# A change to a kernel

A Trainium2 kernel in raw Bass. Each change is traced through the code before it is run; then its result is given, and at the end why.

## The inputs

From the reference program:

~~~python
kernel_name = 'mk_adaln_attn_ffn_d1_seqx_r8_682e4a'
~~~

The reference program's inputs, by name, type and shape:

~~~text
x: float32 [4, 256, 256]
fside_BxSxS_0: float32 [4, 256, 256]
cond_512: float32 [4, 64]
L0_cond_w: float32 [256]
L0_cond_u: float32 [256]
L0_attn_w_qkv: float32 [768, 256]
L0_attn_b_qkv: float32 [768]
L0_attn_w_out: float32 [256, 256]
L0_attn_b_out: float32 [256]
L0_cond2_w: float32 [256]
L0_cond2_u: float32 [256]
L0_ffn_W_up: float32 [1024, 256]
L0_ffn_W_gate: float32 [1024, 256]
L0_ffn_W_down: float32 [256, 1024]
~~~

## The kernel

This version passes the check below. Parts that the changes do not touch are left out, as marked.

~~~python
from contextlib import ExitStack
import concourse.bass as bass
from concourse import mybir
from concourse.alu_op_type import AluOpType as ALU
ACT = mybir.ActivationFunctionType
AX = mybir.AxisListType
F32 = mybir.dt.float32
F16 = mybir.dt.float16
BF16 = mybir.dt.bfloat16
P = 128
B, T, C = 4, 256, 256
TD = 64
H, HD = 16, 16
E = 1024
CT = C // P
QT = T // P
ET = E // P
EG = 2
NG = ET // EG
CW = CT * T
HP = H // 2
NJ = HP // CT
NT = 6
RING = 3
HI_ACT = (0, 2, 3, 5)
LO_POOL = (1, 3)
SOFTMAX_SCALE = HD ** -0.5
CLAMP = 30.0
DEN_MIN = 1e-8
QUANT_EPS = 1e-8
X_SCALE = 16.0
ROUND = 1.5 * 2 ** 23
MASKED = -1e30
STACK = 64
ROW_MAX = STACK - 1
HALF_ONES = 0x3C003C00
V_W, V_U, V_BQ, V_BK, V_BO, V_COLS = 0, 4, 8, 10, 12, 14
def build(nc, x_d, k_d, cond_d, vec_d, bv_d, wqkv_d, wo_d, wup_d, wgate_d, wdown_d, out_d):
    with ExitStack() as ctx:
        def sb(name, shape, dt=F32):
            return ctx.enter_context(nc.sbuf_tensor(name, shape, dt))
        def sem(name):
            return ctx.enter_context(nc.semaphore(name))
# ... lines 44 to 52 left out
        identity = sb("identity", [P, P])
# ... lines 54 to 75 left out
        wkv2 = sb("wkv2", [P, B, CW])
        halves = sb("halves", [P, 2, 2, CT, T], F16)
        stack = sb("stack", [P, 2, HP, T], F16)
        v_sb = sb("v_sb", [P, QT, H, HD])
        v_hi = sb("v_hi", [P, QT, H, HD + 1], F16)
        v_lo = sb("v_lo", [P, QT, H, HD], F16)
        row_max = sb("row_max", [P, QT, H])
        neg_max = sb("neg_max", [H, T], F16)
        probs = sb("probs", [P, RING, 2 * 512])
        probs_hi = sb("probs_hi", [P, NT, 2 * 512], F16)
        probs_lo = sb("probs_lo", [P, NT, 2 * 512], F16)
        row_rec = sb("row_rec", [P, QT, H])
        heads = sb("heads", [P, QT, H, HD])
        heads_t = sb("heads_t", [P, CT, T])
        sig_x1 = sb("sig_x1", [P, CW])
        x2_hi = sb("x2_hi", [P, CT, T], F16)
# ... lines 92 to 102 left out
        wide = [ctx.enter_context(nc.psum_tensor(f"wide{i}", [P, 2, 512], F32)) for i in range(2)]
        attn_ps = ctx.enter_context(nc.psum_tensor("attn_ps", [P, QT, 512], F32))
        acc_ps = ctx.enter_context(nc.psum_tensor("acc_ps", [P, CT, T], F32))
        turn_ps = ctx.enter_context(nc.psum_tensor("turn_ps", [P, CT, T], F32))
        k_in0, k_in, x_in0, x_in, small_in, bv_in, wqkv_in, wo_in = (
            sem(n) for n in ("k_in0", "k_in", "x_in0", "x_in", "small_in", "bv_in", "wqkv_in", "wo_in"))
        w_in = [sem(f"w_in{i}") for i in range(3)]
        blank, zeros_q, ident_made, masks_made, v_ones = (
            sem(n) for n in ("blank", "zeros_q", "ident_made", "masks_made", "v_ones"))
        tsum_done, tf_done, half_done, expw_done, decayw_done, decay_done, gain_done, sigx_done = (
            sem(n) for n in ("tsum_done", "tf_done", "half_done", "expw_done", "decayw_done",
                             "decay_done", "gain_done", "sigx_done"))
# ... lines 115 to 124 left out
        recn_done = [sem(f"recn_done{c}") for c in range(2)]
        numsig_done, wkv1_done, wkv2_done = (sem(n) for n in ("numsig_done", "wkv1_done", "wkv2_done"))
        qk_done, hi_done, lo_done = ([sem(f"{n}_{side}") for side in "qk"] for n in ("proj_done", "hi_done", "lo_done"))
        v_proj_done, v_done, stack_free, stack_in, max_row_in = (
            sem(n) for n in ("v_proj_done", "v_done", "stack_free", "stack_in", "max_row_in"))
        score_done, max_done, max_turned, neg_done, score_t_done, prob_done, av_done = (
            sem(n) for n in ("score_done", "max_done", "max_turned", "neg_done", "score_t_done",
                             "prob_done", "av_done"))
        vsum_done, vhi_done, probhi_dve, problo_dve, problo_pool, expt_done, tfsum_done = (
            sem(n) for n in ("vsum_done", "vhi_done", "probhi_dve", "problo_dve", "problo_pool",
                             "expt_done", "tfsum_done"))
        rowrec_done, heads_done, heads_turned, heads_t_done, proj_done, x1_done = (
            sem(n) for n in ("rowrec_done", "heads_done", "heads_turned", "heads_t_done",
                             "proj_done", "x1_done"))
        sigx1_done, x2_done, x2hi_done, x2lo_done = (
            sem(n) for n in ("sigx1_done", "x2_done", "x2hi_done", "x2lo_done"))
        abs_done, abs_total, scale_done, inv_done, scaled_done, round_done, tern_done = (
# ... lines 142 to 145 left out
        ug_done, hid_done, hidhi_done, hidlo_done, down_done, y_done, y_out_in = (
            sem(n) for n in ("ug_done", "hid_done", "hidhi_done", "hidlo_done",
                             "down_done", "y_done", "y_out_in"))
        HI_DVE = tuple(j for j in range(NT) if j not in HI_ACT)
        LO_DVE = tuple(j for j in range(NT) if j not in LO_POOL)
        def upto(tiles, b, j):
            return len(tiles) * b + tiles.index(j) + 1
        def after_first(b):
            return not isinstance(b, int) or b > 0
        def high_ready(engine, b, j):
            if j in HI_ACT:
                engine.wait_ge(prob_done, NT * b + j + 1)
            else:
                engine.wait_ge(probhi_dve, upto(HI_DVE, b, j))
        def low_ready(engine, b, j):
            if j in LO_POOL:
                engine.wait_ge(problo_pool, upto(LO_POOL, b, j))
            else:
                engine.wait_ge(problo_dve, upto(LO_DVE, b, j))
        SPREAD = ((0, 0), (1, 0), (0, 1))
        def flat(ap):
            return ap.rearrange("p a b -> p (a b)")
        block = ctx.enter_context(nc.Block())
        @block.sync
        def _(sp):
            sp.dma_start(k_t[:, 0], k_d[:, 0]).then_inc(k_in0, 16)
            sp.dma_start(vec[:, :], vec_d).then_inc(small_in, 16)
            sp.dma_start(cond_b[:, :, :], cond_d.partition_broadcast(P)).then_inc(small_in, 16)
            sp.dma_start(x_t[:, 0], x_d[:, 0]).then_inc(x_in0, 16)
            sp.dma_start(wqkv[:, :, :], wqkv_d).then_inc(wqkv_in, 16)
            sp.dma_start(bv_b[:, :], bv_d.partition_broadcast(P)).then_inc(bv_in, 16)
            sp.dma_start(k_t[:, 1:B], k_d[:, 1:B]).then_inc(k_in, 16)
            sp.dma_start(x_t[:, 1:B], x_d[:, 1:B]).then_inc(x_in, 16)
            for i, w_d in enumerate((wup_d, wgate_d, wdown_d)):
                sp.dma_start(w_raw[i][:, :], w_d).then_inc(w_in[i], 16)
            sp.dma_start(wo[:, :, :], wo_d).then_inc(wo_in, 16)
            sp.wait_ge(zeros_q, 1)
            with sp.Fori(1, B + 1) as batch:
                sp.wait_ge(stack_free, batch)
                for side in (1, 0):
                    sp.wait_ge(hi_done[side], batch)
                    for r, parts in enumerate(SPREAD):
                        if parts[side] == 0:
                            sp.dma_start(stack[r::4, side, :, :], halves[:, side, 0, :, :]).then_inc(stack_in, 16)
                for side in (1, 0):
                    sp.wait_ge(lo_done[side], batch)
                    for r, parts in enumerate(SPREAD):
                        if parts[side] == 1:
                            sp.dma_start(stack[r::4, side, :, :], halves[:, side, 1, :, :]).then_inc(stack_in, 16)
                sp.wait_ge(neg_done, batch)
                sp.dma_start(stack[ROW_MAX::STACK, 0, :, :], neg_max[:, :]).then_inc(max_row_in, 16)
            for b in range(B):
                sp.wait_ge(y_done, b + 1)
                sp.dma_start(out_d[:, b], x_t[:, b]).then_inc(y_out_in, 16)
            sp.wait_ge(y_out_in, 16 * B)
        @block.gpsimd
        def _(pool):
            def scan_input(b):
                nc.gpsimd.tensor_tensor(ek[:, 0, :], ek[:, 1, :], flat(k_t[:, b]), ALU.mult).then_inc(ekv_done, 1)
            def low_values(b):
                pool.wait_ge(vhi_done, b + 1)
                nc.gpsimd.tensor_tensor(v_lo[:, :, :, :], v_sb[:, :, :, :], v_hi[:, :, :, 0:HD],
                                        ALU.subtract).then_inc(v_done, 1)
            def differences(b, c):
                e = extra[:, c]
                nc.gpsimd.tensor_tensor(e[:, 1, :], e[:, 1, :], ek[:, 1, :], ALU.subtract).then_inc(dif_done, 1)
            def extra_products(b, c):
                e = extra[:, c]
                pool.wait_ge(dif_done, 2 * b + c + 1)
                nc.gpsimd.tensor_tensor(e[:, 0, :], e[:, 1, :], flat(k_t[:, b]), ALU.mult).then_inc(extra_done, 1)
            def add_extra(c, b):
                pool.wait_ge(extra_done, 2 * b + 1 + c)
                pool.wait_ge(fwd_done[c], 4 * b + 4)
                nc.gpsimd.tensor_tensor(fwd[c][:, :, :], fwd[c][:, :, :], extra[:, c],
                                        ALU.add).then_inc(fwd_extra[c], 1)
            def sums(c, b):
                pool.wait_ge(fwd_extra[c], b + 1)
                pool.wait_ge(bwd_done[c], 4 * b + 4)
                nc.gpsimd.tensor_tensor(bwd[c][:, :, :], bwd[c][:, :, :], fwd[c][:, :, :],
                                        ALU.add).then_inc(sum_done[c], 1)
            def gate_first(b):
                pool.wait_ge(sigx_done, min(b, 1) + 1)
                pool.wait_ge(sum_done[0], b + 1)
                nc.gpsimd.tensor_tensor(bwd[0][:, 0, :], bwd[0][:, 0, :], sig_x[:, b],
                                        ALU.mult).then_inc(numsig_done, 1)
            def low_hidden(b, g):
                pool.wait_ge(hidhi_done, NG * b + g + 1)
                nc.gpsimd.tensor_tensor(hid_lo[:, g % 2], hid[:, g % 2], hid_hi[:, g % 2],
                                        ALU.subtract).then_inc(hidlo_done, 1)
            def low_probs(b, j):
                high_ready(pool, b, j)
                nc.gpsimd.tensor_tensor(probs_lo[:, j, :], probs[:, j % RING, :], probs_hi[:, j, :],
                                        ALU.subtract).then_inc(problo_pool, 1)
            nc.gpsimd.memset(identity[:, :], 0.0).then_inc(blank, 1)
            nc.gpsimd.memset(mask_qk[:, :], 0.0).then_inc(blank, 1)
            nc.gpsimd.memset(mask_kq[:, :], 0.0).then_inc(blank, 1)
            nc.gpsimd.memset(ones[:, :], 1.0).then_inc(ident_made, 1)
            nc.gpsimd.memset(stack[:, 0].bitcast(mybir.dt.uint32), 0).then_inc(zeros_q, 1)
            nc.gpsimd.memset(stack[:, 1].bitcast(mybir.dt.uint32), HALF_ONES).then_inc(stack_free, 1)
            nc.gpsimd.memset(v_hi[:, :, :, HD:HD + 1], 1.0).then_inc(v_ones, 1)
            pool.wait_ge(ex_exp, 1)
            differences(0, 0)
            extra_products(0, 0)
# ... lines 249 to 262 left out
            for b in range(B):
# ... lines 264 to 274 left out
                if more:
                    differences(b + 1, 1)
                    extra_products(b + 1, 1)
                low_values(b)
                if b:
                    for g in range(NG):
                        low_hidden(b - 1, g)
                if not b:
                    gate_first(b + 1)
                for j in LO_POOL:
                    low_probs(b, j)
                if more:
                    add_extra(1, b + 1)
                    sums(1, b + 1)
        @block.scalar
        def _(act):
            def exp_wkv(b, first=False):
                act.wait_ge(z_done, 5 if first else 10)
                if not first:
                    act.wait_ge(bwd_done[1], 4 * b)
                    act.wait_ge(fwd_extra[1], b)
                nc.scalar.activation(ek[:, 1, :], flat(z_k[:, 0 if first else b - 1]), ACT.Exp)
                nc.scalar.activation(extra[:, :, 1, :], z_u[:, 0 if first else b - 1].rearrange("p w c t -> p w (c t)"),
                                     ACT.Exp).then_inc(ex_exp, 1)
            def first_reciprocal(c, b):
                act.wait_ge(den_done[c], b + 1)
                nc.scalar.activation(rec[c][:, :], bwd[c][:, 1, :], ACT.Ln).then_inc(log_done[c], 1)
                act.wait_ge(log_done[c], b + 1)
                nc.scalar.activation(rec[c][:, :], rec[c][:, :], ACT.Exp, scale=-1.0).then_inc(rec_done[c], 1)
# ... lines 304 to 312 left out
            def silu_up(b, e):
                act.wait_ge(ug_done, ET * b + e + 1)
                nc.scalar.activation(silu[:, e % 2], attn_ps[:, e % 2, 0:T], ACT.Silu,
                                     scale=up_scale[:, 0:1]).then_inc(silu_done, 1)
# ... lines 317 to 321 left out
            def minus_maxima(b):
                act.wait_ge(max_turned, b + 1)
                nc.scalar.activation(neg_max[:, :], turn_ps[0:H, 0, :], ACT.Copy, scale=-1.0).then_inc(neg_done, 1)
            def exp_probs(b, j):
                act.wait_ge(score_t_done, NT * b + j + 1)
                if j in HI_ACT:
                    nc.scalar.activation(probs_hi[:, j, :], flat(wide[j % 2][:, :, :]), ACT.Exp, scale=SOFTMAX_SCALE)
                if j >= RING:
                    low_ready(act, b, j - RING)
                nc.scalar.activation(probs[:, j % RING, :], flat(wide[j % 2][:, :, :]), ACT.Exp,
                                     scale=SOFTMAX_SCALE).then_inc(prob_done, 1)
            def turned_heads(b):
                act.wait_ge(heads_turned, b + 1)
                nc.scalar.activation(heads_t[:, :, :], turn_ps[:, :, :], ACT.Copy).then_inc(heads_t_done, 1)
            def sigmoid_x1(b):
                act.wait_ge(x1_done, 2 * b + 2)
                nc.scalar.activation(sig_x1[:, :], flat(x_t[:, b]), ACT.Exp, scale=-1.0).then_inc(negx1_exp, 1)
                act.wait_ge(negx1_exp, b + 1)
                nc.scalar.activation(sig_x1[:, :], sig_x1[:, :], ACT.Ln, bias=1.0).then_inc(x1_log, 1)
                act.wait_ge(x1_log, b + 1)
                nc.scalar.activation(sig_x1[:, :], sig_x1[:, :], ACT.Exp, scale=-1.0).then_inc(sigx1_done, 1)
# ... lines 343 to 350 left out
            def log_and_exp():
                nc.scalar.preload_act_table_set("natural_log_exp_and_others")
# ... lines 353 to 370 left out
            def scale_weights(i):
                act.wait_ge(inv_done, 1)
                nc.scalar.activation(w_raw[i][:, :], w_raw[i][:, :], ACT.Copy,
                                     scale=w_inv[:, i:i + 1], bias=ROUND).then_inc(scaled_done, 1)
            def step(b, ffn=True, more=True):
                if ffn:
                    if more:
                        exp_wkv(b + 1)
                    turned_heads(b - 1)
                    first_reciprocal(1, b)
                    sigmoid_x1(b - 1)
                    if more:
                        first_reciprocal(0, b + 1)
                    nc.scalar.preload_act_table(ACT.Silu)
                    for e in range(3):
                        silu_up(b - 1, e)
                    high_hidden(b - 1, 0)
                minus_maxima(b)
                if ffn:
                    for e in range(3, ET):
                        silu_up(b - 1, e)
                        if e % EG == 0:
                            high_hidden(b - 1, e // EG - 1)
                    high_hidden(b - 1, NG - 1)
                    log_and_exp()
                for j in range(NT):
                    if not ffn and j == 0:
                        scale_weights(0)
                        scale_weights(1)
                    if not ffn and j == 2:
                        scale_weights(2)
                    exp_probs(b, j)
                    if not ffn and j == 0:
                        first_reciprocal(0, b + 1)
                    if more and j == (3 if ffn else 5):
                        high_halves(b + 1, 1)
                if more:
                    high_halves(b + 1, 0)
# ... lines 409 to 413 left out
            with act.Fori(1, B - 1) as b:
                step(b)
            step(B - 1, more=False)
            turned_heads(B - 1)
            sigmoid_x1(B - 1)
            nc.scalar.preload_act_table(ACT.Silu)
            for e in range(ET):
                silu_up(B - 1, e)
        @block.vector
        def _(dve):
# ... lines 424 to 434 left out
            def exponents(lo, hi):
                nc.vector.tensor_scalar(z_k[:, 0:hi - lo], k_t[:, lo:hi], CLAMP, None, ALU.min).then_inc(z_done, 1)
                for c in range(2):
                    for ct in range(CT):
                        u = vec[:, V_U + 2 * c + ct:V_U + 2 * c + ct + 1]
                        nc.vector.tensor_scalar(z_u[:, 0:hi - lo, c, ct, :], k_t[:, lo:hi, ct, :],
                                                u, CLAMP, ALU.add, ALU.min).then_inc(z_done, 1)
            def scan_input(b):
                dve.wait_ge(ex_exp, b + 1)
                nc.vector.tensor_tensor(ek[:, 0, :], ek[:, 1, :], flat(k_t[:, b]), ALU.mult).then_inc(ekv_done, 1)
            def scans(c, b, backward, parts=(1, 0)):
                dve.wait_ge(ex_exp, b + 1)
                if c == 1 and backward and after_first(b):
                    dve.wait_ge(wkv2_done, b)
                for half in parts:
                    if half == 0:
                        dve.wait_ge(ekv_done, b + 1)
                    for ct in range(CT):
                        scan(c, b, half, ct, backward)
            def sums(c, b):
                dve.wait_ge(fwd_extra[c], b + 1)
                dve.wait_ge(bwd_done[c], 4 * b + 4)
                nc.vector.tensor_tensor(bwd[c][:, :, :], bwd[c][:, :, :], fwd[c][:, :, :],
                                        ALU.add).then_inc(sum_done[c], 1)
            def bound_denominator(c, b):
                dve.wait_ge(sum_done[c], b + 1)
                nc.vector.tensor_scalar(bwd[c][:, 1, :], bwd[c][:, 1, :], DEN_MIN, None,
                                        ALU.max).then_inc(den_done[c], 1)
# ... lines 463 to 480 left out
            def low_halves(b, side):
# ... lines 482 to 485 left out
                for ct in range(CT):
                    lo = nc.vector.scalar_tensor_tensor(
                        halves[:, side, 1, ct, :], bank[:, ct, :], vec[:, bias + ct:bias + ct + 1],
                        halves[:, side, 0, ct, :], ALU.add, ALU.subtract)
                lo.then_inc(lo_done[side], 1)
            def values(b):
                dve.wait_ge(v_proj_done, b + 1)
                bias = bv_b[:, :].rearrange("p (h d) -> p h d", h=H)
                for kt in range(QT):
                    src = wide[1][:, 0, kt * C:(kt + 1) * C].rearrange("p (h d) -> p h d", h=H)
                    nc.vector.tensor_tensor(v_sb[:, kt], src, bias, ALU.add).then_inc(vsum_done, 1)
                dve.wait_ge(vsum_done, 2 * b + 2)
                if after_first(b):
                    dve.wait_ge(av_done, b)
                    dve.wait_ge(v_done, b)
                nc.vector.tensor_copy(v_hi[:, :, :, 0:HD], v_sb[:, :, :, :]).then_inc(vhi_done, 1)
            def maxima(b, j):
                if j == 0 and after_first(b):
                    dve.wait_ge(max_turned, b)
                dve.wait_ge(score_done, NT * b + j + 1)
                if j < 2:
                    qt, pair0, per = 0, 4 * j, 4
                else:
                    qt, pair0, per = 1, 2 * (j - 2), 2
                out = row_max[:, qt, :].rearrange("p (a q) -> p a q", a=2)[:, :, pair0:pair0 + per]
                src = wide[j % 2][:, :, :].rearrange("p a (q k) -> p a q k", q=per)
                nc.vector.tensor_reduce(out, src, AX.X, ALU.max).then_inc(max_done, 1)
            def high_probs(b, j):
                dve.wait_ge(prob_done, NT * b + j + 1)
                nc.vector.tensor_copy(probs_hi[:, j, :], probs[:, j % RING, :]).then_inc(probhi_dve, 1)
            def low_probs(b, j):
                high_ready(dve, b, j)
                nc.vector.tensor_tensor(probs_lo[:, j, :], probs[:, j % RING, :], probs_hi[:, j, :],
                                        ALU.subtract).then_inc(problo_dve, 1)
            def normalize(b):
                dve.wait_ge(av_done, b + 1)
                got = attn_ps[:, :, 0:H * (HD + 1)].rearrange("p q (h e) -> p q h e", h=H)
                nc.vector.reciprocal(row_rec[:, :, :], got[:, :, :, HD]).then_inc(rowrec_done, 1)
                dve.wait_ge(rowrec_done, b + 1)
                nc.vector.tensor_tensor(heads[:, :, :, :], got[:, :, :, 0:HD],
                                        row_rec[:, :, :].unsqueeze(3).broadcast_to([P, QT, H, HD]),
                                        ALU.mult).then_inc(heads_done, 1)
            def residual(b):
                dve.wait_ge(proj_done, b + 1)
                for ct in range(CT):
                    nc.vector.scalar_tensor_tensor(x_t[:, b, ct, :], acc_ps[:, ct, :],
                                                   vec[:, V_BO + ct:V_BO + ct + 1], x_t[:, b, ct, :],
                                                   ALU.add, ALU.add).then_inc(x1_done, 1)
# ... lines 534 to 587 left out
            dve.wait_ge(x_in0, 16)
            dve.wait_ge(ex_exp, 1)
            exponents(1, B)
            values(0)
            for j in range(NT):
                maxima(0, j)
            dve.wait_ge(abs_total, 1)
# ... lines 595 to 605 left out
            def round_weights(i):
                dve.wait_ge(scaled_done, i + 1)
                nc.vector.tensor_scalar(w_tern[i][:, :], w_raw[i][:, :], -ROUND, 1.0,
                                        ALU.add, ALU.min).then_inc(round_done, 1)
                dve.wait_ge(round_done, i + 1)
                nc.vector.tensor_scalar(w_tern[i][:, :], w_tern[i][:, :], -1.0, None, ALU.max).then_inc(tern_done, 1)
            def step(b, ffn=True, more=True):
                if ffn:
                    normalize(b - 1)
                    values(b)
                    bound_denominator(1, b)
                if more:
                    scans(0, b + 1, False)
                    scans(0, b + 1, True)
                if ffn:
                    residual(b - 1)
                    maxima(b, 0)
                    maxima(b, 1)
                    if more:
                        bound_denominator(0, b + 1)
                    ffn_input(b - 1)
                    maxima(b, 2)
                    maxima(b, 3)
                    gate(b - 1, 0)
                    maxima(b, 4)
                    gate(b - 1, 1)
                    maxima(b, 5)
                    gate(b - 1, 2)
                    for stage in range(3):
                        if more:
                            divide(0, b + 1, (stage,))
                        gate(b - 1, stage + 3)
                    divide(1, b, (0, 1))
                    gate(b - 1, 6)
                    gate(b - 1, 7)
                    divide(1, b, (2,))
                else:
                    divide(1, b)
                    sums(0, b + 1)
                    bound_denominator(0, b + 1)
                for j in range(NT):
                    if j in HI_DVE:
                        high_probs(b, j)
                    if j in LO_DVE:
                        low_probs(b, j)
                    if not ffn and j in (0, 2, 3):
                        round_weights(max(j - 1, 0))
                    if j == 0 and ffn:
                        finish(b - 1)
                    if j == 1 and not ffn:
                        divide(0, b + 1)
                    if j == 1 and more:
                        scans(1, b + 1, False)
                    if j == 2 and more:
                        scans(1, b + 1, True)
                    if j == 4 and more and ffn:
                        low_halves(b + 1, 1)
                if not ffn:
                    low_halves(b + 1, 1)
                if more:
                    low_halves(b + 1, 0)
# ... lines 667 to 686 left out
        def _(pe):
# ... lines 688 to 702 left out
            def values(b):
                if after_first(b):
                    pe.wait_ge(prob_done, NT * b)
                for kt in range(QT):
                    for dt in range(CT):
                        mm = nc.tensor.matmul(wide[1][:, 0, kt * C:(kt + 1) * C], wkv1[:, dt, kt * P:(kt + 1) * P],
                                              wqkv[:, dt, 2 * C:3 * C], start=(kt == 0 and dt == 0),
                                              stop=(dt == CT - 1), skip_group_check=True)
                mm.then_inc(v_proj_done, 1)
            def keep_busy(n, bank=attn_ps[:, 1, :]):
                for _ in range(n):
                    nc.tensor.matmul(bank, identity_b[:, :],
                                     mask_kq[:, :].unsqueeze(1).broadcast_to([P, 4, P]), start=True, stop=True)
# ... lines 716 to 743 left out
            def rows(side, a, pair, n, lo, hi):
                return stack[STACK * a:STACK * a + n, side, pair, lo:hi]
            def scores(b, j):
                if j == 0:
                    pe.wait_ge(stack_in, 32 * len(SPREAD) * (b + 1))
                if j == 1:
                    pe.wait_ge(vsum_done, 2 * (b + 1))
                if j >= 2:
                    pe.wait_ge(max_done, NT * b + j - 1)
                pair0, per, width = (4 * j, 4, P) if j < 2 else (2 * (j - 2), 2, T)
                q0 = 0 if j < 2 else P
                tile = wide[j % 2][:, :, :].rearrange("p a (q k) -> p a q k", q=per)
                for a in range(2):
                    nc.tensor.matmul(tile[:, a, :, width - P:width], identity_b[:, :],
                                     mask_qk[:, :].unsqueeze(1).broadcast_to([P, per, P]),
                                     start=True, stop=False, skip_group_check=True)
                for i in range(per):
                    for a in range(2):
                        mm = nc.tensor.matmul(tile[:, a, i, :], rows(0, a, pair0 + i, ROW_MAX, q0, q0 + P),
                                              rows(1, a, pair0 + i, ROW_MAX, 0, width),
                                              start=False, stop=True, skip_group_check=True)
                mm.then_inc(score_done, 1)
# ... lines 766 to 771 left out
            def score_t(b, j):
# ... lines 773 to 782 left out
                for i in range(per):
                    for a in range(2):
                        mm = nc.tensor.matmul(tile[:, a, i, :],
                                              rows(1, a, pair0 + i, STACK, k0, k0 + P),
                                              rows(0, a, pair0 + i, STACK, T - width, T),
                                              start=False, stop=True, skip_group_check=True)
                mm.then_inc(score_t_done, 1)
            def weigh(b, j):
                if j == 0:
                    pe.wait_ge(v_done, b + 1)
                    if after_first(b):
                        pe.wait_ge(hid_done, ET * b)
                high_ready(pe, b, j)
                low_ready(pe, b, j)
                pair0, per = (2 * j, 2) if j < 4 else (4 * (j - 4), 4)
                kt = 0 if j < 4 else 1
                hi, lo = (t[:, j, :].rearrange("p (a s q) -> p a s q", a=2, s=per)
                          for t in (probs_hi, probs_lo))
                for i in range(2 * per):
                    h = 2 * pair0 + i
                    for qt in ((0, 1) if j < 4 else (1,)):
                        q0 = qt * P if j < 4 else 0
                        at = h * (HD + 1)
                        for p, v, n in ((hi, v_hi, HD + 1), (hi, v_lo, HD), (lo, v_hi, HD + 1)):
                            mm = nc.tensor.matmul(attn_ps[:, qt, at:at + n], p[:, i % 2, i // 2, q0:q0 + P],
                                                  v[:, kt, h, :], start=(j == 0 and h == 0 and p is hi and v is v_hi),
                                                  stop=(p is lo and (qt == 0 or j >= 4)), skip_group_check=True)
                if j == NT - 4:
                    mm.then_inc(stack_free, 1)
                if j == NT - 1:
                    mm.then_inc(av_done, 1)
            def turn_heads(b):
                pe.wait_ge(heads_done, b + 1)
                pe.wait_ge(neg_done, b + 1)
                for qt in range(QT):
                    for ct in range(CT):
                        src = heads[:, qt, ct * 8:(ct + 1) * 8, :].rearrange("p h d -> p (h d)")
                        mm = nc.tensor.transpose(turn_ps[:, ct, qt * P:(qt + 1) * P], src, identity[:, :])
                mm.then_inc(heads_turned, 1)
            def project(b):
                pe.wait_ge(heads_t_done, b + 1)
                for et in range(CT):
                    for dt in range(CT):
                        mm = nc.tensor.matmul(acc_ps[:, et, :], wo[:, dt, et * P:(et + 1) * P], heads_t[:, dt, :],
                                              start=(et == 0 and dt == 0), stop=(dt == CT - 1),
                                              skip_group_check=True)
                mm.then_inc(proj_done, 1)
# ... lines 830 to 843 left out
            keep_busy(0)
            pe.wait_ge(abs_done, 3)
            nc.tensor.matmul(acc_ps[:, 0, 0:3], ones[:, :], abs_sum[:, :], start=True, stop=True).then_inc(abs_total, 1)
            pe.wait_ge(v_ones, 1)
            def step(b, ffn=True, more=True):
                if ffn:
                    turn_heads(b - 1)
                    keep_busy(4)
                    project(b - 1)
                    for j in range(4):
                        scores(b, j)
                    keep_busy(3)
                    up_gate(b - 1, 0)
                    scores(b, 4)
                    up_gate(b - 1, 1)
                    scores(b, 5)
                    up_gate(b - 1, 2)
                    turn_maxima(b)
                    for e in range(3, ET):
                        up_gate(b - 1, e)
                        if e in (5, 7):
                            down(b - 1, e // EG - 2)
                score_t(b, 0)
                score_t(b, 1)
                if ffn:
                    down(b - 1, 2)
                    down(b - 1, 3)
                score_t(b, 2)
                if more and ffn:
                    queries_or_keys(b + 1, 1)
                score_t(b, 3)
                weigh(b, 0)
                score_t(b, 4)
                weigh(b, 1)
                score_t(b, 5)
                if not ffn:
                    queries_or_keys(b + 1, 1)
                if more:
                    queries_or_keys(b + 1, 0)
                weigh(b, 2)
                weigh(b, 3)
                weigh(b, 4)
                weigh(b, 5)
                if more:
                    values(b + 1)
# ... lines 889 to 891 left out
            with pe.Fori(1, B - 1) as b:
                step(b)
            step(B - 1, more=False)
            keep_busy(5, wide[1][:, 1, :])
            turn_heads(B - 1)
            keep_busy(4)
            project(B - 1)
            keep_busy(12)
            for e in range(ET):
# ... lines 901 to 905 left out
def kernel(x, fside_BxSxS_0, cond_512, L0_cond_w, L0_cond_u, L0_attn_w_qkv, L0_attn_b_qkv, L0_attn_w_out,
# ... lines 907 to 910 left out
    def tiles_first(a):
        a = np.asarray(a)
        return np.ascontiguousarray(a.reshape(a.shape[0] // P, P, -1).transpose(1, 0, 2))
    def tokens(a):
        return np.ascontiguousarray(np.asarray(a).reshape(B, T, CT, P).transpose(3, 0, 2, 1))
    ct, a, i, j = np.meshgrid(np.arange(CT), np.arange(2), np.arange(HD), np.arange(NJ), indexing="ij")
    order = ((2 * CT * j + 2 * ct + a) * HD + i).reshape(-1)
    order = np.concatenate([order, C + order, 2 * C + np.arange(C)])
    bias = np.asarray(L0_attn_b_qkv)[order].reshape(3, C)
    vectors = np.stack([np.asarray(v) for v in (L0_cond_w, L0_cond2_w, L0_cond_u, L0_cond2_u,
                                                bias[0], bias[1], L0_attn_b_out)])
    arrays = {
        "x_d": tokens(x),
        "k_d": tokens(fside_BxSxS_0),
        "cond_d": np.ascontiguousarray(np.asarray(cond_512)),
        "vec_d": np.ascontiguousarray(vectors.reshape(V_COLS, P).T),
        "bv_d": np.ascontiguousarray(bias[2]),
        "wqkv_d": tiles_first(np.asarray(L0_attn_w_qkv)[order].T),
        "wo_d": tiles_first(np.asarray(L0_attn_w_out).T),
        "wup_d": tiles_first(np.asarray(L0_ffn_W_up).T).reshape(P, -1),
        "wgate_d": tiles_first(np.asarray(L0_ffn_W_gate).T).reshape(P, -1),
        "wdown_d": tiles_first(np.asarray(L0_ffn_W_down).T).reshape(P, -1),
    }
    nc = bacc.Bacc("TRN2", target_bir_lowering=False, num_devices=1)
    aps = [nc.dram_tensor(n, a.shape, mybir.dt.from_np(a.dtype), kind="ExternalInput").ap()
           for n, a in arrays.items()]
    out = nc.dram_tensor("out_d", (P, B, CT, T), F32, kind="ExternalOutput").ap()
# ... lines 938 to 942 left out
~~~

## The check

Each version is built for the chip and then run in the instruction-level simulator with its race detector on. The run must end, and the outputs must be finite and agree with the reference within bounds. A version can fail by a data race, a semaphore race, a deadlock, NaN or inf, wrong values, a read of memory that it has not written, or a refusal by the build. The simulator fills memory that was never written with NaN and refuses most reads of bytes that still belong to an earlier tile.

## Change 1, to the kernel above

~~~diff
--- before.py
+++ after.py
@@ -21,9 +21,7 @@
 HP = H // 2
 NJ = HP // CT
 NT = 6
-RING = 3
-HI_ACT = (0, 2, 3, 5)
-LO_POOL = (1, 3)
+PAIR = 2 * HD
 SOFTMAX_SCALE = HD ** -0.5
 CLAMP = 30.0
 DEN_MIN = 1e-8
@@ -76,16 +74,12 @@
         wkv2 = sb("wkv2", [P, B, CW])
         halves = sb("halves", [P, 2, 2, CT, T], F16)
         stack = sb("stack", [P, 2, HP, T], F16)
-        v_sb = sb("v_sb", [P, QT, H, HD])
-        v_hi = sb("v_hi", [P, QT, H, HD + 1], F16)
-        v_lo = sb("v_lo", [P, QT, H, HD], F16)
+        v_pad = sb("v_pad", [P, QT, PAIR * H + HD])
+        ones_pad = sb("ones_pad", [P, PAIR + HD])
         row_max = sb("row_max", [P, QT, H])
         neg_max = sb("neg_max", [H, T], F16)
-        probs = sb("probs", [P, RING, 2 * 512])
-        probs_hi = sb("probs_hi", [P, NT, 2 * 512], F16)
-        probs_lo = sb("probs_lo", [P, NT, 2 * 512], F16)
-        row_rec = sb("row_rec", [P, QT, H])
-        heads = sb("heads", [P, QT, H, HD])
+        probs = sb("probs", [P, NT, 2 * 512])
+        row_rec = sb("row_rec", [P, CW])
         heads_t = sb("heads_t", [P, CT, T])
         sig_x1 = sb("sig_x1", [P, CW])
         x2_hi = sb("x2_hi", [P, CT, T], F16)
@@ -107,8 +101,8 @@
         k_in0, k_in, x_in0, x_in, small_in, bv_in, wqkv_in, wo_in = (
             sem(n) for n in ("k_in0", "k_in", "x_in0", "x_in", "small_in", "bv_in", "wqkv_in", "wo_in"))
         w_in = [sem(f"w_in{i}") for i in range(3)]
-        blank, zeros_q, ident_made, masks_made, v_ones = (
-            sem(n) for n in ("blank", "zeros_q", "ident_made", "masks_made", "v_ones"))
+        blank, zeros_q, ident_made, masks_made, v_zeros, v_ones = (
+            sem(n) for n in ("blank", "zeros_q", "ident_made", "masks_made", "v_zeros", "v_ones"))
         tsum_done, tf_done, half_done, expw_done, decayw_done, decay_done, gain_done, sigx_done = (
             sem(n) for n in ("tsum_done", "tf_done", "half_done", "expw_done", "decayw_done",
                              "decay_done", "gain_done", "sigx_done"))
@@ -125,17 +119,14 @@
         recn_done = [sem(f"recn_done{c}") for c in range(2)]
         numsig_done, wkv1_done, wkv2_done = (sem(n) for n in ("numsig_done", "wkv1_done", "wkv2_done"))
         qk_done, hi_done, lo_done = ([sem(f"{n}_{side}") for side in "qk"] for n in ("proj_done", "hi_done", "lo_done"))
-        v_proj_done, v_done, stack_free, stack_in, max_row_in = (
-            sem(n) for n in ("v_proj_done", "v_done", "stack_free", "stack_in", "max_row_in"))
+        v_proj_done, stack_free, stack_in, max_row_in = (
+            sem(n) for n in ("v_proj_done", "stack_free", "stack_in", "max_row_in"))
         score_done, max_done, max_turned, neg_done, score_t_done, prob_done, av_done = (
             sem(n) for n in ("score_done", "max_done", "max_turned", "neg_done", "score_t_done",
                              "prob_done", "av_done"))
-        vsum_done, vhi_done, probhi_dve, problo_dve, problo_pool, expt_done, tfsum_done = (
-            sem(n) for n in ("vsum_done", "vhi_done", "probhi_dve", "problo_dve", "problo_pool",
-                             "expt_done", "tfsum_done"))
-        rowrec_done, heads_done, heads_turned, heads_t_done, proj_done, x1_done = (
-            sem(n) for n in ("rowrec_done", "heads_done", "heads_turned", "heads_t_done",
-                             "proj_done", "x1_done"))
+        vsum_done, expt_done, tfsum_done = (sem(n) for n in ("vsum_done", "expt_done", "tfsum_done"))
+        rowlog_done, rowrec_done, heads_t_done, proj_done, x1_done = (
+            sem(n) for n in ("rowlog_done", "rowrec_done", "heads_t_done", "proj_done", "x1_done"))
         sigx1_done, x2_done, x2hi_done, x2lo_done = (
             sem(n) for n in ("sigx1_done", "x2_done", "x2hi_done", "x2lo_done"))
         abs_done, abs_total, scale_done, inv_done, scaled_done, round_done, tern_done = (
@@ -146,22 +137,8 @@
         ug_done, hid_done, hidhi_done, hidlo_done, down_done, y_done, y_out_in = (
             sem(n) for n in ("ug_done", "hid_done", "hidhi_done", "hidlo_done",
                              "down_done", "y_done", "y_out_in"))
-        HI_DVE = tuple(j for j in range(NT) if j not in HI_ACT)
-        LO_DVE = tuple(j for j in range(NT) if j not in LO_POOL)
-        def upto(tiles, b, j):
-            return len(tiles) * b + tiles.index(j) + 1
         def after_first(b):
             return not isinstance(b, int) or b > 0
-        def high_ready(engine, b, j):
-            if j in HI_ACT:
-                engine.wait_ge(prob_done, NT * b + j + 1)
-            else:
-                engine.wait_ge(probhi_dve, upto(HI_DVE, b, j))
-        def low_ready(engine, b, j):
-            if j in LO_POOL:
-                engine.wait_ge(problo_pool, upto(LO_POOL, b, j))
-            else:
-                engine.wait_ge(problo_dve, upto(LO_DVE, b, j))
         SPREAD = ((0, 0), (1, 0), (0, 1))
         def flat(ap):
             return ap.rearrange("p a b -> p (a b)")
@@ -202,10 +179,6 @@
         def _(pool):
             def scan_input(b):
                 nc.gpsimd.tensor_tensor(ek[:, 0, :], ek[:, 1, :], flat(k_t[:, b]), ALU.mult).then_inc(ekv_done, 1)
-            def low_values(b):
-                pool.wait_ge(vhi_done, b + 1)
-                nc.gpsimd.tensor_tensor(v_lo[:, :, :, :], v_sb[:, :, :, :], v_hi[:, :, :, 0:HD],
-                                        ALU.subtract).then_inc(v_done, 1)
             def differences(b, c):
                 e = extra[:, c]
                 nc.gpsimd.tensor_tensor(e[:, 1, :], e[:, 1, :], ek[:, 1, :], ALU.subtract).then_inc(dif_done, 1)
@@ -232,17 +205,16 @@
                 pool.wait_ge(hidhi_done, NG * b + g + 1)
                 nc.gpsimd.tensor_tensor(hid_lo[:, g % 2], hid[:, g % 2], hid_hi[:, g % 2],
                                         ALU.subtract).then_inc(hidlo_done, 1)
-            def low_probs(b, j):
-                high_ready(pool, b, j)
-                nc.gpsimd.tensor_tensor(probs_lo[:, j, :], probs[:, j % RING, :], probs_hi[:, j, :],
-                                        ALU.subtract).then_inc(problo_pool, 1)
             nc.gpsimd.memset(identity[:, :], 0.0).then_inc(blank, 1)
             nc.gpsimd.memset(mask_qk[:, :], 0.0).then_inc(blank, 1)
             nc.gpsimd.memset(mask_kq[:, :], 0.0).then_inc(blank, 1)
             nc.gpsimd.memset(ones[:, :], 1.0).then_inc(ident_made, 1)
             nc.gpsimd.memset(stack[:, 0].bitcast(mybir.dt.uint32), 0).then_inc(zeros_q, 1)
             nc.gpsimd.memset(stack[:, 1].bitcast(mybir.dt.uint32), HALF_ONES).then_inc(stack_free, 1)
-            nc.gpsimd.memset(v_hi[:, :, :, HD:HD + 1], 1.0).then_inc(v_ones, 1)
+            nc.gpsimd.memset(v_pad[:, :, :], 0.0).then_inc(v_zeros, 1)
+            nc.gpsimd.memset(ones_pad[:, 0:HD], 0.0).then_inc(v_ones, 1)
+            nc.gpsimd.memset(ones_pad[:, HD:PAIR], 1.0).then_inc(v_ones, 1)
+            nc.gpsimd.memset(ones_pad[:, PAIR:PAIR + HD], 0.0).then_inc(v_ones, 1)
             pool.wait_ge(ex_exp, 1)
             differences(0, 0)
             extra_products(0, 0)
@@ -275,14 +247,11 @@
                 if more:
                     differences(b + 1, 1)
                     extra_products(b + 1, 1)
-                low_values(b)
                 if b:
                     for g in range(NG):
                         low_hidden(b - 1, g)
                 if not b:
                     gate_first(b + 1)
-                for j in LO_POOL:
-                    low_probs(b, j)
                 if more:
                     add_extra(1, b + 1)
                     sums(1, b + 1)
@@ -324,15 +293,17 @@
                 nc.scalar.activation(neg_max[:, :], turn_ps[0:H, 0, :], ACT.Copy, scale=-1.0).then_inc(neg_done, 1)
             def exp_probs(b, j):
                 act.wait_ge(score_t_done, NT * b + j + 1)
-                if j in HI_ACT:
-                    nc.scalar.activation(probs_hi[:, j, :], flat(wide[j % 2][:, :, :]), ACT.Exp, scale=SOFTMAX_SCALE)
-                if j >= RING:
-                    low_ready(act, b, j - RING)
-                nc.scalar.activation(probs[:, j % RING, :], flat(wide[j % 2][:, :, :]), ACT.Exp,
+                if j == 0 and after_first(b):
+                    act.wait_ge(av_done, b)
+                nc.scalar.activation(probs[:, j, :], flat(wide[j % 2][:, :, :]), ACT.Exp,
                                      scale=SOFTMAX_SCALE).then_inc(prob_done, 1)
-            def turned_heads(b):
-                act.wait_ge(heads_turned, b + 1)
-                nc.scalar.activation(heads_t[:, :, :], turn_ps[:, :, :], ACT.Copy).then_inc(heads_t_done, 1)
+            def row_reciprocals(b):
+                act.wait_ge(av_done, b + 1)
+                if after_first(b):
+                    act.wait_ge(heads_t_done, b)
+                nc.scalar.activation(row_rec[:, :], attn_ps[:, 1, :], ACT.Ln).then_inc(rowlog_done, 1)
+                act.wait_ge(rowlog_done, b + 1)
+                nc.scalar.activation(row_rec[:, :], row_rec[:, :], ACT.Exp, scale=-1.0).then_inc(rowrec_done, 1)
             def sigmoid_x1(b):
                 act.wait_ge(x1_done, 2 * b + 2)
                 nc.scalar.activation(sig_x1[:, :], flat(x_t[:, b]), ACT.Exp, scale=-1.0).then_inc(negx1_exp, 1)
@@ -376,7 +347,7 @@
                 if ffn:
                     if more:
                         exp_wkv(b + 1)
-                    turned_heads(b - 1)
+                    row_reciprocals(b - 1)
                     first_reciprocal(1, b)
                     sigmoid_x1(b - 1)
                     if more:
@@ -414,7 +385,7 @@
             with act.Fori(1, B - 1) as b:
                 step(b)
             step(B - 1, more=False)
-            turned_heads(B - 1)
+            row_reciprocals(B - 1)
             sigmoid_x1(B - 1)
             nc.scalar.preload_act_table(ACT.Silu)
             for e in range(ET):
@@ -490,15 +461,13 @@
                 lo.then_inc(lo_done[side], 1)
             def values(b):
                 dve.wait_ge(v_proj_done, b + 1)
+                if after_first(b):
+                    dve.wait_ge(av_done, b)
                 bias = bv_b[:, :].rearrange("p (h d) -> p h d", h=H)
                 for kt in range(QT):
                     src = wide[1][:, 0, kt * C:(kt + 1) * C].rearrange("p (h d) -> p h d", h=H)
-                    nc.vector.tensor_tensor(v_sb[:, kt], src, bias, ALU.add).then_inc(vsum_done, 1)
-                dve.wait_ge(vsum_done, 2 * b + 2)
-                if after_first(b):
-                    dve.wait_ge(av_done, b)
-                    dve.wait_ge(v_done, b)
-                nc.vector.tensor_copy(v_hi[:, :, :, 0:HD], v_sb[:, :, :, :]).then_inc(vhi_done, 1)
+                    out = v_pad[:, kt, HD:].rearrange("p (h d) -> p h d", h=H)[:, :, 0:HD]
+                    nc.vector.tensor_tensor(out, src, bias, ALU.add).then_inc(vsum_done, 1)
             def maxima(b, j):
                 if j == 0 and after_first(b):
                     dve.wait_ge(max_turned, b)
@@ -510,21 +479,10 @@
                 out = row_max[:, qt, :].rearrange("p (a q) -> p a q", a=2)[:, :, pair0:pair0 + per]
                 src = wide[j % 2][:, :, :].rearrange("p a (q k) -> p a q k", q=per)
                 nc.vector.tensor_reduce(out, src, AX.X, ALU.max).then_inc(max_done, 1)
-            def high_probs(b, j):
-                dve.wait_ge(prob_done, NT * b + j + 1)
-                nc.vector.tensor_copy(probs_hi[:, j, :], probs[:, j % RING, :]).then_inc(probhi_dve, 1)
-            def low_probs(b, j):
-                high_ready(dve, b, j)
-                nc.vector.tensor_tensor(probs_lo[:, j, :], probs[:, j % RING, :], probs_hi[:, j, :],
-                                        ALU.subtract).then_inc(problo_dve, 1)
             def normalize(b):
-                dve.wait_ge(av_done, b + 1)
-                got = attn_ps[:, :, 0:H * (HD + 1)].rearrange("p q (h e) -> p q h e", h=H)
-                nc.vector.reciprocal(row_rec[:, :, :], got[:, :, :, HD]).then_inc(rowrec_done, 1)
                 dve.wait_ge(rowrec_done, b + 1)
-                nc.vector.tensor_tensor(heads[:, :, :, :], got[:, :, :, 0:HD],
-                                        row_rec[:, :, :].unsqueeze(3).broadcast_to([P, QT, H, HD]),
-                                        ALU.mult).then_inc(heads_done, 1)
+                nc.vector.tensor_tensor(flat(heads_t[:, :, :]), attn_ps[:, 0, :], row_rec[:, :],
+                                        ALU.mult).then_inc(heads_t_done, 1)
             def residual(b):
                 dve.wait_ge(proj_done, b + 1)
                 for ct in range(CT):
@@ -588,6 +546,7 @@
             dve.wait_ge(x_in0, 16)
             dve.wait_ge(ex_exp, 1)
             exponents(1, B)
+            dve.wait_ge(v_zeros, 1)
             values(0)
             for j in range(NT):
                 maxima(0, j)
@@ -611,9 +570,9 @@
                 nc.vector.tensor_scalar(w_tern[i][:, :], w_tern[i][:, :], -1.0, None, ALU.max).then_inc(tern_done, 1)
             def step(b, ffn=True, more=True):
                 if ffn:
-                    normalize(b - 1)
                     values(b)
                     bound_denominator(1, b)
+                    normalize(b - 1)
                 if more:
                     scans(0, b + 1, False)
                     scans(0, b + 1, True)
@@ -644,10 +603,6 @@
                     sums(0, b + 1)
                     bound_denominator(0, b + 1)
                 for j in range(NT):
-                    if j in HI_DVE:
-                        high_probs(b, j)
-                    if j in LO_DVE:
-                        low_probs(b, j)
                     if not ffn and j in (0, 2, 3):
                         round_weights(max(j - 1, 0))
                     if j == 0 and ffn:
@@ -709,7 +664,7 @@
                                               wqkv[:, dt, 2 * C:3 * C], start=(kt == 0 and dt == 0),
                                               stop=(dt == CT - 1), skip_group_check=True)
                 mm.then_inc(v_proj_done, 1)
-            def keep_busy(n, bank=attn_ps[:, 1, :]):
+            def keep_busy(n, bank=wide[1][:, 1, :]):
                 for _ in range(n):
                     nc.tensor.matmul(bank, identity_b[:, :],
                                      mask_kq[:, :].unsqueeze(1).broadcast_to([P, 4, P]), start=True, stop=True)
@@ -789,36 +744,28 @@
                 mm.then_inc(score_t_done, 1)
             def weigh(b, j):
                 if j == 0:
-                    pe.wait_ge(v_done, b + 1)
+                    pe.wait_ge(vsum_done, 2 * b + 2)
                     if after_first(b):
                         pe.wait_ge(hid_done, ET * b)
-                high_ready(pe, b, j)
-                low_ready(pe, b, j)
-                pair0, per = (2 * j, 2) if j < 4 else (4 * (j - 4), 4)
-                kt = 0 if j < 4 else 1
-                hi, lo = (t[:, j, :].rearrange("p (a s q) -> p a s q", a=2, s=per)
-                          for t in (probs_hi, probs_lo))
-                for i in range(2 * per):
-                    h = 2 * pair0 + i
-                    for qt in ((0, 1) if j < 4 else (1,)):
-                        q0 = qt * P if j < 4 else 0
-                        at = h * (HD + 1)
-                        for p, v, n in ((hi, v_hi, HD + 1), (hi, v_lo, HD), (lo, v_hi, HD + 1)):
-                            mm = nc.tensor.matmul(attn_ps[:, qt, at:at + n], p[:, i % 2, i // 2, q0:q0 + P],
-                                                  v[:, kt, h, :], start=(j == 0 and h == 0 and p is hi and v is v_hi),
-                                                  stop=(p is lo and (qt == 0 or j >= 4)), skip_group_check=True)
+                pe.wait_ge(prob_done, NT * b + j + 1)
+                per, kt, q0 = (2, 0, 0) if j < 4 else (4, 1, P)
+                prob = probs[:, j, :].rearrange("p (a s q) -> p a s q", a=2, s=per)
+                for first in range(0, 2 * per, 4):
+                    for what in range(2):
+                        for i in range(first, first + 4):
+                            h = (4 * j if j < 4 else 8 * (j - 4)) + i
+                            lo, ct, second = 32 * (i % 4), h // 8, h // 4 % 2
+                            at = PAIR * h + HD * (1 - second)
+                            left = (v_pad[:, kt, at:at + PAIR] if what == 0
+                                    else ones_pad[:, HD * (1 - second):HD * (1 - second) + PAIR])
+                            mm = nc.tensor.matmul(attn_ps[lo:lo + 32, what, ct * T + q0:(ct + 1) * T], left,
+                                                  prob[:, i % 2, i // 2, :], start=(j == 0),
+                                                  stop=(second == 1 and (j >= 4 or q0 == 0)),
+                                                  skip_group_check=True)
                 if j == NT - 4:
                     mm.then_inc(stack_free, 1)
                 if j == NT - 1:
                     mm.then_inc(av_done, 1)
-            def turn_heads(b):
-                pe.wait_ge(heads_done, b + 1)
-                pe.wait_ge(neg_done, b + 1)
-                for qt in range(QT):
-                    for ct in range(CT):
-                        src = heads[:, qt, ct * 8:(ct + 1) * 8, :].rearrange("p h d -> p (h d)")
-                        mm = nc.tensor.transpose(turn_ps[:, ct, qt * P:(qt + 1) * P], src, identity[:, :])
-                mm.then_inc(heads_turned, 1)
             def project(b):
                 pe.wait_ge(heads_t_done, b + 1)
                 for et in range(CT):
@@ -844,10 +791,9 @@
             keep_busy(0)
             pe.wait_ge(abs_done, 3)
             nc.tensor.matmul(acc_ps[:, 0, 0:3], ones[:, :], abs_sum[:, :], start=True, stop=True).then_inc(abs_total, 1)
-            pe.wait_ge(v_ones, 1)
+            pe.wait_ge(v_ones, 3)
             def step(b, ffn=True, more=True):
                 if ffn:
-                    turn_heads(b - 1)
                     keep_busy(4)
                     project(b - 1)
                     for j in range(4):
@@ -892,9 +838,7 @@
             with pe.Fori(1, B - 1) as b:
                 step(b)
             step(B - 1, more=False)
-            keep_busy(5, wide[1][:, 1, :])
-            turn_heads(B - 1)
-            keep_busy(4)
+            keep_busy(9)
             project(B - 1)
             keep_busy(12)
             for e in range(ET):
@@ -917,6 +861,7 @@
     order = ((2 * CT * j + 2 * ct + a) * HD + i).reshape(-1)
     order = np.concatenate([order, C + order, 2 * C + np.arange(C)])
     bias = np.asarray(L0_attn_b_qkv)[order].reshape(3, C)
+    turned = np.arange(C).reshape(CT, 2, 4, HD).transpose(0, 2, 1, 3).reshape(-1)
     vectors = np.stack([np.asarray(v) for v in (L0_cond_w, L0_cond2_w, L0_cond_u, L0_cond2_u,
                                                 bias[0], bias[1], L0_attn_b_out)])
     arrays = {
@@ -926,7 +871,7 @@
         "vec_d": np.ascontiguousarray(vectors.reshape(V_COLS, P).T),
         "bv_d": np.ascontiguousarray(bias[2]),
         "wqkv_d": tiles_first(np.asarray(L0_attn_w_qkv)[order].T),
-        "wo_d": tiles_first(np.asarray(L0_attn_w_out).T),
+        "wo_d": tiles_first(np.asarray(L0_attn_w_out).T[turned]),
         "wup_d": tiles_first(np.asarray(L0_ffn_W_up).T).reshape(P, -1),
         "wgate_d": tiles_first(np.asarray(L0_ffn_W_gate).T).reshape(P, -1),
         "wdown_d": tiles_first(np.asarray(L0_ffn_W_down).T).reshape(P, -1),
~~~

### Trace

1. The hunks in order.
- Constants: `RING`, `HI_ACT`, `LO_POOL` go; `PAIR = 32` comes.
- SBUF: `v_sb`, `v_hi`, `v_lo`, `probs_hi`, `probs_lo`, `heads` go. `v_pad` [128,2,528] and `ones_pad` [128,48] come. `probs` becomes [128,6,1024] fp32, `row_rec` [128,512].
- Semaphores: `v_zeros`, `rowlog_done` come; `v_done`, `vhi_done`, `probhi_dve`, `problo_*`, `heads_done`, `heads_turned` go. The ready helpers go.
- Pool: `low_values`, `low_probs` go; memsets for the two pads come.
- Activation: `exp_probs` writes fp32 only; `turned_heads` becomes `row_reciprocals` (reads `attn_ps` bank 1).
- Vector: `values` writes `v_pad`; `high_probs`, `low_probs` go; `normalize` writes `heads_t` and moves after `bound_denominator(1, b)`; a `v_zeros` wait comes.
- PE: the default bank of `keep_busy` moves from `attn_ps[:, 1, :]` to `wide[1][:, 1, :]`; `weigh` is rewritten with 32-partition outputs; `turn_heads` goes; `v_ones` is waited to 3; the tail has `keep_busy(9)`.
- Host: rows of `wo_d` are permuted by `turned`.

2. Space. Removed per partition: 2048+1088+1024+12288+12288+12288+128+2048 = 43200 bytes. Added: 4224+192+24576+2048 = 31040 bytes. SBUF use shrinks.

3. Does the pad hold values where `weigh` looks? `out = v_pad[:, kt, HD:]` is 512 wide, so 16 groups of 32, of which 0:16 are written. Head h sits at 16+32h to 32+32h. With `second` 0, `at = 32h+16`: values, then zeros. With `second` 1, `at = 32h`: zeros, then values. The last slice, h=15, `second` 1, covers 480 to 512, inside 528. `ones_pad` is zeros 0:16, ones 16:32, zeros 32:48; the slices 16:48 and 0:32 match. The bytes come from the Pool memsets, with `v_zeros` waited by DVE before `values(0)` and `v_ones` reaching 3 waited by PE.

4. Accumulation in `attn_ps`. At j=0, h is 0 to 3, `lo` is 0, 32, 64, 96, `ct` 0, and every matmul has `start=True`, one per bank and quadrant. The Trainium skill's PSUM page says such a matmul clears the bits of the whole bank over the quadrants it writes. j=1 has h 4 to 7, `second` 1, and adds on columns 0:256. j=2 has h 8 to 11, `ct` 1, columns 256:512 with clear bits: overwrite. j=3 adds. j=4 has per 4, `kt` 1, columns 128:256, h 0 to 7; j=5 columns 384:512, h 8 to 15. All 512 columns of both banks end up written on all partitions. The group for `first = 4` at j=4 gives `second` 1, as wanted. `prob[:, i % 2, i // 2, :]` is 256 wide for j<4 and 128 wide after, equal to the output width. Start partitions 0, 32, 64, 96 are legal column tiles.

5. Head order after normalization. Partition is 32·(i%4) + 16·second + d, and head is 8·ct + 4·second + i%4. `turned` reshapes to (ct, second, four, d) and transposes to (ct, four, second, d), the same map. `project` contracts `wo[:, dt]` with `heads_t[:, dt, :]`, so the rows agree.

6. Reciprocals. ACT takes `Ln` of bank 1, waits `rowlog_done`, then `Exp` with scale -1. `normalize` waits `rowrec_done`, and reads one PSUM and one SBUF input, which is legal. `row_rec` is reused behind `heads_t_done`. `heads_t` for b-1 is written after DVE ran `residual(b-2)`, which waited on `proj_done`, so the previous `project` has read it.

7. Removed waits. `turn_heads` waited on `neg_done`, which guarded `turn_ps`. SP waits on `neg_done` before it leaves a batch and issues the next batch's stack copies, and `scores(b, 0)` waits on the full `stack_in`; that keeps the later `turn_maxima` behind the earlier `minus_maxima`. `v_pad` overwrites wait on `av_done`, and `exp_probs` at j=0 waits on `av_done` too. `weigh` waits on `prob_done` per tile and on `vsum_done` 2b+2.

8. Could the new order deadlock? In step b, DVE runs `values(b)`, then `bound_denominator(1, b)`, then `normalize(b-1)`. ACT runs `exp_wkv(b + 1)`, `row_reciprocals(b-1)`, then `first_reciprocal(1, b)`. `row_reciprocals(b-1)` needs `av_done` b from PE's prior step; `sum_done[1]` for b comes from the Pool trip before, which needs only work of earlier steps. PE's `project(b-1)` waits on `heads_t_done`, and its preceding instructions wait on nothing from it. The printed lines show no cycle.

9. The new `keep_busy` target, call by call. The function has no wait and increments nothing; it writes all 512 columns with `start=True`.
- `keep_busy(4)` at the head of a step: `values` of the previous step wrote `wide[1][:, 0, ...]`, the other bank, and DVE reads only that bank. The last reader of bank 1 is `exp_probs(b-1, 5)`, which `weigh` and `values` waited for through `prob_done`. Clean. It had to leave `attn_ps` bank 1, since ACT now reads that there.
- `keep_busy(3)` stands after `for j in range(4): scores(b, j)` and keeps its default argument. What is live in `wide[1][:, 1, :]` there?

10. Following that at b=1. `scores(1, 3)` uses `tile = wide[3 % 2]`, so `wide[1]`, and its loop `for a in range(2)` fills both banks. Its last matmul brings `score_done` to 6+4 = 10. DVE's `maxima(1, 3)` waits for 10 and reads `src = wide[j % 2][:, :, :]`, bank 1 included. PE next issues three `keep_busy` matmuls into `wide[1][:, 1, :]`. The first PE wait on that maximum is in `scores(1, 5)`: `pe.wait_ge(max_done, NT * b + j - 1)` = 10, which is the count after `maxima(1, 3)`, and it comes later in PE order. `up_gate` also comes after. So nothing orders the PE writes against the DVE read.

11. Is there an accidental order? `score_done` orders only the scores before the read, not the filler after. DVE also has `ffn_input(0)` and `maxima(1, 2)` before it reaches `maxima(1, 3)`, so the filler would normally land first and replace the scores of the a=1 heads with mask values. Both orders are possible by the semaphores, and the skill's PSUM page also calls a PE write with a VectorE access on one bank and quadrant a collision. Formerly the filler went to `attn_ps` bank 1, whose contents had been consumed.

12. Remaining places. The tail's `keep_busy(9)` follows `weigh(B-1, 5)`, which waited for every `prob_done`, so bank 1 is idle. `keep_busy(12)` after `project` meets no `wide` reader in the printed lines. Any calls inside the left-out startup lines cannot be judged. Step 0 has `ffn=False` and no filler, so the conflict arises first in step 1, and again in steps 2 and 3.

13. Weighing. The layout, accumulation, permutation and waits of the new `weigh` hold. The filler against `maxima(b, 3)` is unordered on every schedule, and the race detector should report it before any output comparison; wrong row maxima would be the later consequence. The forecast is a data race on `wide[1]` bank 1.

Verdict before the run: it fails with a data race (chance of passing: 4 in 100).

### Result

The version failed with a data race.

~~~text
PsumBankConflict: PSUM bank conflict (core 0): DVE READ(wide1) and the earlier PE WRITE(wide1) both use PSUM bank 3, partitions 0-31, and nothing orders them: the earlier instruction is PE instruction #242 and engine DVE is only synchronized with PE instructions through #239.
Prior Instruction I-1324 :  PE Matmult out=[dt.float32@wide1_set+512:[[1024, 128], [1, 512]]] in=[dt.bfloat16@mask_kq_set:[[128, 128], [0, 4], [1, 128]], dt.bfloat16@identity_b_set:[[128, 128], [1, 128]]] start_tensor_calc=True stop_tensor_calc=True tile_size=(128, 128) tile_position=(0, 0) 
Current Instruction I-802 : DVE TensorReduce wait:S[score_done]>=R[DVE_tmp_799] out=[dt.float32@row_max_set+18:[[32, 128], [8, 2], [1, 2]]] in=[dt.float32@wide1_set:[[1024, 128], [256, 4], [1, 256]]] op=AluOpType.max axis=AxisListType.X  update:S[max_done]++1
~~~

## Trying a fix

Steps 9 to 11 found it: PE #242 is the last filler of `keep_busy(3)`, while DVE's `maxima(b, 3)` knows PE only through #239. The repair needs an idle bank; `attn_ps[:, 1, :]` is free because `project(b - 1)` waited on `heads_t_done`. The other printed calls meet no reader.

~~~diff
--- before.py
+++ after.py
@@ -799,5 +799,5 @@
                     for j in range(4):
                         scores(b, j)
-                    keep_busy(3)
+                    keep_busy(3, attn_ps[:, 1, :])
                     up_gate(b - 1, 0)
                     scores(b, 4)
~~~

ACT's `Ln` read of the bank precedes `rowrec_done`, then `normalize`, `heads_t_done` and `project`, so the three fillers come after every reader; `up_gate` overwrites them in PE order, as in the passing kernel. No space or semaphore count changes. The remaining risk is a second fault hidden by the first: filler calls in left-out lines, fp32 column-tiled accumulation, or numerical bounds. The printed waits and the head permutation hold, so a pass is likely. Chance of passing: 87 in 100.

The patched version passed the check.

The patched version was not run on a chip. Any `keep_busy` calls in left-out lines were part of the passing run, so the check found no fault in them, but they cannot be traced from the printed text. The patch cures the fault: it adds no wait and keeps the change, whose fillers before `project` stay on `wide[1]`. The printed lines show no other place to mend.

## Why change 1 failed

The deciding rule, from the message and the Trainium skill's PSUM page, is that two engines on one bank and quadrant must be ordered. That page reports an error and wrong reads on trn2 when the accesses overlap. Before the change this filler wrote `attn_ps[:, 1, :]`, whose read by `normalize` came before `heads_done`, on which PE had waited in `turn_heads`.

The trace in hindsight. Steps 9 and 10 decided it, and they hold. The message settles step 11: the order is missing, and the filler came before the read in that run. It does not settle steps 3 to 8; the patched version, which keeps those parts, passed, and so supports them for the simulator. Step 12 left the omitted startup lines unjudged, and step 10 needed nothing from `up_gate` or `turn_maxima`, whose lines are left out, since both come later in PE order.

To carry over. When the default target of a filler matmul helper moves to another PSUM bank, check every call that keeps the default: which engine may still read or write that bank there, and which wait orders that access against the filler. Data in the filler's bank that is still to be read needs a PE wait that covers its reader before the filler; otherwise the filler goes to an idle bank.
